# A change to a kernel

A Trainium2 kernel in Tile. Each change is traced through the code before it is run; then its result is given, and at the end why.

## The inputs

From the reference program:

~~~python
kernel_name = 'mk_decoder_preln_d2_seqx_r8_1fea44'
~~~

The reference program's inputs, by name, type and shape:

~~~text
x: float32 [4, 256, 256]
ctx_1024: float32 [4, 256, 128]
L0_attn_Wq: float32 [256, 256]
L0_attn_Wk: float32 [64, 256]
L0_attn_Wv: float32 [64, 256]
L0_attn_Wo: float32 [256, 256]
L0_xattn_in_proj_w: float32 [256, 128]
L0_xattn_conv_w: float32 [256, 1, 4]
L0_xattn_conv_b: float32 [256]
L0_xattn_x_proj_w: float32 [40, 256]
L0_xattn_dt_proj_w: float32 [256, 8]
L0_xattn_dt_proj_b: float32 [256]
L0_xattn_A_log: float32 [256, 16]
L0_xattn_D: float32 [256]
L0_ffn_gate_w: float32 [704, 256]
L0_ffn_up_w: float32 [704, 256]
L0_ffn_down_w: float32 [256, 704]
L0_ffn_gate_s: float32 [704]
L0_ffn_up_s: float32 [704]
L0_ffn_down_s: float32 [256]
L1_attn_w_qkv: float32 [3072, 256]
L1_attn_w_o: float32 [256, 2048]
L1_attn_qn_g: float32 [128]
L1_attn_qn_b: float32 [128]
L1_attn_kn_g: float32 [128]
L1_attn_kn_b: float32 [128]
L1_xattn_in_proj_w: float32 [256, 128]
L1_xattn_conv_w: float32 [256, 4]
L1_xattn_conv_b: float32 [256]
L1_xattn_x_proj_w: float32 [40, 256]
L1_xattn_dt_proj_w: float32 [256, 8]
L1_xattn_dt_proj_b: float32 [256]
L1_xattn_A_log: float32 [256, 16]
L1_xattn_D: float32 [256]
L1_ffn_Wr: float32 [32, 256]
L1_ffn_br: float32 [32]
L1_ffn_W1: float32 [32, 128, 256]
L1_ffn_W2: float32 [32, 256, 128]
L1_ffn_Ws1: float32 [256, 256]
L1_ffn_Ws2: float32 [256, 256]
~~~

## The kernel

This version passes the check below. Parts that the changes do not touch are left out, as marked.

~~~python
import math
from contextlib import ExitStack
import concourse.bass as bass
import concourse.tile as tile
from concourse import mybir
from concourse.masks import make_identity
from concourse._compat import with_exitstack
F32 = mybir.dt.float32
AF = mybir.ActivationFunctionType
ALU = mybir.AluOpType
AX = mybir.AxisListType
P = 128
B, S, HID = 4, 256, 256
NT = B * S // P
TOK = B * S
M_CONVW, M_CONVB, M_DTB, M_D, M_ALOG, M_COLS = 0, 8, 10, 12, 14, 46
P_GATES, P_UPS, P_COLS = 2 * M_COLS, 2 * M_COLS + 6, 2 * M_COLS + 12
R_DOWNS, R_BR, R_QG, R_QB, R_KG, R_KB, R_COLS = 0, 256, 288, 416, 544, 672, 800
C_COS0, C_SIN0, C_MASK0, C_COS1, C_SIN1, C_MASK1, C_COLS = 0, 64, 128, 512, 768, 1024, 1408
INTER = 704
NIC = 6
NH1, NKV1, D1 = 16, 4, 128
NE, EM = 32, 128
NEG = -1.0e30
SOFTCAP = 30.0
E_LOW = math.exp(-SOFTCAP)
@with_exitstack
def decoder_kernel(
    ctx: ExitStack,
    tc: tile.TileContext,
# ... lines 31 to 54 left out
):
    nc = tc.nc
    mm = nc.tensor.matmul
    cpool = ctx.enter_context(tc.tile_pool(name="cpool", bufs=1))
    small = ctx.enter_context(tc.tile_pool(name="small", bufs=4))
    work = ctx.enter_context(tc.tile_pool(name="work", bufs=2))
    psum = []
    def ps():
        return psum[-1].tile([P, 512], F32, tag="ps", name="ps")
    x = cpool.tile([P, NT, HID], F32, name="x")
    x_tok = x_in.rearrange("(t p) d -> p t d", p=P)
    cst = cpool.tile([P, C_COLS], F32, name="cst")
    par = cpool.tile([P, P_COLS], F32, name="par")
    row = cpool.tile([P, R_COLS], F32, name="row")
    ctxT = cpool.tile([P, TOK], F32, name="ctxT")
    wqkv1 = cpool.tile([P, 2, 3072], F32, name="wqkv1")
    mw = []
    for l in range(2):
        mw.append(
            (
                cpool.tile([P, 256], F32, name=f"inproj{l}"),
                cpool.tile([P, 2, 40], F32, name=f"xproj{l}"),
                cpool.tile([8, 256], F32, name=f"dtproj{l}"),
            )
        )
    ident = cpool.tile([P, P], F32, name="ident")
    make_identity(nc, ident)
    nhalf = cpool.tile([P, 24], F32, name="nhalf")
    nc.gpsimd.memset(nhalf, -0.5)
    dpool = ctx.enter_context(tc.tile_pool(name="dpool", bufs=1, space=bass.MemoryType.DRAM))
# ... lines 85 to 90 left out
        for dst, s in zip(mw[l], src):
            nc.scalar.dma_start(out=dst, in_=s)
    nc.scalar.dma_start(out=row, in_=rows.to_broadcast([P, R_COLS]))
    def ln_stats(srcs):
        n = len(srcs)
        mv = small.tile([P, n, 2], F32, tag="ln_mv", name="ln_mv")
        for i, s in enumerate(srcs):
            st = small.tile([P, 6], F32, tag="ln_st", name="ln_st")
            nc.vector.bn_stats(st, s)
            nc.vector.bn_aggr(mv[:, i, :], st)
        rs = small.tile([P, n], F32, tag="ln_rs", name="ln_rs")
        nc.vector.tensor_scalar(rs, mv[:, :, 1], 1e-5, None, ALU.add)
        nc.gpsimd.tensor_tensor(rs, rs, nhalf[:, 0:n], ALU.pow)
        return mv, rs
    def ln_transposed(b, dst):
        mv, rs = ln_stats([x[:, 2 * b + c, :] for c in range(2)])
        pt = ps()
        for c in range(2):
            xn = work.tile([P, HID], F32, tag="xn", name="xn")
            nc.vector.tensor_scalar(
                xn, x[:, 2 * b + c, :], mv[:, c, 0:1], rs[:, c : c + 1], ALU.subtract, ALU.mult
            )
            for f in range(2):
                nc.tensor.transpose(
                    pt[:, f * 256 + c * P : f * 256 + (c + 1) * P], xn[:, f * P : (f + 1) * P], ident
                )
        nc.scalar.copy(dst, pt.rearrange("p (f t) -> p f t", f=2))
    front = ctx.enter_context(tc.tile_pool(name="front", bufs=1))
    scan = ctx.enter_context(tc.tile_pool(name="scan", bufs=3))
    y_of = {}
    def tmp(name):
        return front.tile([P, 2 * (S + 3)], F32, tag="tmp", name=name, bufs=4)
    def mamba_front(l, bp):
        inproj, xproj, dtproj = mw[l]
        o = l * M_COLS
        cols = slice(bp * 512, (bp + 1) * 512)
        u = front.tile([P, 2, 512], F32, tag="u", name="u")
        dt = front.tile([P, 2, 512], F32, tag="dt", name="dt", bufs=2)
        du = front.tile([P, 2, 512], F32, tag="du", name="du", bufs=2)
        y = front.tile([P, 2, 512], F32, tag="y", name="y", bufs=2)
        xdbl = front.tile([40, 512], F32, tag="xdbl", name="xdbl")
        negA = front.tile([P, 32], F32, tag="negA", name="negA", bufs=2)
        bc = dpool.tile([32, 512], F32, name=f"bc{l}{bp}")
        for c in range(2):
            xp = tmp("xp").rearrange("p (b t) -> p b t", b=2)
            nc.gpsimd.memset(xp[:, :, 0:3], 0.0)
            pi = ps()
            mm(pi, lhsT=inproj[:, c * P : (c + 1) * P], rhs=ctxT[:, cols], start=True, stop=True)
            nc.scalar.copy(xp[:, :, 3 : S + 3], pi.rearrange("p (b t) -> p b t", b=2))
            cv = tmp("cv")[:, 0:512].rearrange("p (b t) -> p b t", b=2)
            w = o + M_CONVW + 4 * c
# ... lines 142 to 152 left out
        px = ps()
        for c in range(2):
            mm(px[0:40, :], lhsT=xproj[:, c, :], rhs=u[:, c, :], start=(c == 0), stop=(c == 1))
        nc.scalar.copy(xdbl, px[0:40, :])
        nc.sync.dma_start(out=bc, in_=xdbl[8:40, :])
        nc.scalar.activation(negA, par[:, o + M_ALOG : o + M_ALOG + 32], AF.Exp)
        nc.vector.tensor_scalar(negA, negA, 1e-25, -1.0, ALU.max, ALU.mult)
        parts = []
        for c in range(2):
            bias = par[:, o + M_DTB + c : o + M_DTB + c + 1]
            pd = ps()
            mm(pd, lhsT=dtproj[:, c * P : (c + 1) * P], rhs=xdbl[0:8, :], start=True, stop=True)
            e, e1 = tmp("sp_e")[:, 0:512], tmp("sp_e1")[:, 0:512]
            nc.scalar.activation(e, pd, AF.Abs, bias=bias)
            nc.scalar.activation(dt[:, c, :], pd, AF.Relu, bias=bias)
            nc.scalar.activation(e, e, AF.Exp, scale=-1.0)
            nc.vector.tensor_scalar(e1, e, 1.0, None, ALU.add)
            parts.append((c, e, e1))
        for c, e, e1 in parts:
# ... lines 172 to 180 left out
            )
        y_of[l, bp] = y
        return dt, du, y, negA, bc
    def mamba_scan(parts, psd):
        dt, du, y, negA, bc = parts
        for n in range(16):
            bt = scan.tile([P, 512], F32, tag="bt", name="bt")
            ct = scan.tile([P, 512], F32, tag="ct", name="ct")
            for dst, r in ((bt, n), (ct, 16 + n)):
                nc.sync.dma_start(out=dst, in_=bc[r : r + 1, :].to_broadcast([P, 512]))
            for c in range(2):
                a = c * 16 + n
                h = psd.tile([P, 512], F32, tag="h", name="h")
                nc.scalar.activation(h, dt[:, c, :], AF.Exp, scale=negA[:, a : a + 1])
                db = scan.tile([P, 512], F32, tag="db", name="db")
                nc.gpsimd.tensor_mul(db, bt, du[:, c, :])
                nc.vector.tensor_tensor_scan(h, h, db, 0.0, ALU.mult, ALU.add)
                hc = scan.tile([P, 512], F32, tag="hc", name="hc", bufs=2)
                nc.vector.tensor_mul(hc, h, ct)
                nc.gpsimd.tensor_add(y[:, c, :], y[:, c, :], hc)
            yield
    def run(gen, steps=99):
        for _ in range(steps):
            if next(gen, "end") == "end":
                break
    def mamba_gate(l, b):
        mv, rs = ln_stats([x[:, 2 * b + c, :] for c in range(2)])
        nb = small.tile([P, 2], F32, tag="g_nb", name="g_nb")
        nc.vector.scalar_tensor_tensor(nb, mv[:, :, 0], -1.0, rs, ALU.mult, ALU.mult)
        pt = ps()
        for c in range(2):
            sz = work.tile([P, S], F32, tag="sz", name="sz")
            nc.scalar.activation(
                sz, x[:, 2 * b + c, :], AF.Silu, bias=nb[:, c : c + 1], scale=rs[:, c : c + 1]
            )
            yg = work.tile([P, S], F32, tag="yg", name="yg")
            nc.gpsimd.tensor_mul(yg, y_of[l, b // 2][:, c, (b % 2) * S : (b % 2 + 1) * S], sz)
            for lh in range(2):
                nc.tensor.transpose(
                    pt[:, lh * 256 + c * P : lh * 256 + (c + 1) * P],
                    yg[:, lh * P : (lh + 1) * P],
                    ident,
                )
        xb = x[:, 2 * b : 2 * b + 2, :]
        nc.vector.tensor_add(xb, xb, pt.rearrange("p (t d) -> p t d", t=2))
    stage_a = ctx.enter_context(ExitStack())
    psum_a = [
        stage_a.enter_context(tc.tile_pool(name=n, bufs=k, space=bass.MemoryType.PSUM))
        for n, k in (("psp", 5), ("psd", 3))
    ]
    psum.append(psum_a[0])
    with ExitStack() as ph:
        wp = ph.enter_context(tc.tile_pool(name="a0w", bufs=1))
        ap = ph.enter_context(tc.tile_pool(name="a0", bufs=2))
        wqkv0 = wp.tile([P, 2, 384], F32, name="wqkv0")
        nc.sync.dma_start(out=wqkv0, in_=wqkv0_in)
        wo0 = wp.tile([P, 2, HID], F32, name="wo0")
        nc.sync.dma_start(out=wo0, in_=wo0_in)
        e_low = wp.tile([P, P], F32, name="e_low")
        nc.gpsimd.memset(e_low, E_LOW)
        far = wp.tile([P, 384], F32, name="far")
        nc.vector.tensor_scalar(far, cst[:, C_MASK0 : C_MASK0 + 384], 1.0, 500.0, ALU.subtract, ALU.mult)
        def attention0(b):
            xnT = work.tile([P, 2, S], F32, tag="xnT", name="xnT")
            ln_transposed(b, xnT)
            r = ap.tile([P, 2, 12, 32], F32, tag="r", name="r")
            rr = ap.tile([P, 2, 10, 32], F32, tag="rr", name="rr")
            for c in range(2):
                pq = ps()
                for f in range(2):
                    mm(
                        pq[:, 0:384],
                        lhsT=xnT[:, f, c * P : (c + 1) * P],
                        rhs=wqkv0[:, f, :],
# ... lines 255 to 271 left out
            mean = small.tile([P, 24], F32, tag="a0_mean", name="a0_mean")
# ... lines 273 to 276 left out
            sq = ap.tile([P, 24, 32], F32, tag="sq", name="sq")
            nc.scalar.activation(sq, rf, AF.Square)
            rs = small.tile([P, 2, 12], F32, tag="a0_rs", name="a0_rs")
# ... lines 280 to 283 left out
            qn = ap.tile([P, 2, 8, 32], F32, tag="qn", name="qn")
            krep = ap.tile([P, 2, 2, 4, 32], F32, tag="krep", name="krep")
            vn = ap.tile([P, 2, 2, 33], F32, tag="vn", name="vn")
# ... lines 287 to 293 left out
            qkT = ap.tile([P, 4, S], F32, tag="qkT", name="qkT")
            for c in range(2):
                nc.vector.tensor_mul(
                    krep[:, c],
                    r[:, c, 8:10, :].unsqueeze(2).to_broadcast([P, 2, 4, 32]),
                    rs[:, c, 8:10].unsqueeze(2).unsqueeze(3).to_broadcast([P, 2, 4, 32]),
                )
                pt = ps()
                for g in range(2):
                    nc.tensor.transpose(
                        pt[:, g * P : (g + 1) * P],
                        qn[:, c, 4 * g : 4 * g + 4, :].rearrange("p h d -> p (h d)"),
                        ident,
# ... lines 307 to 315 left out
            at = ap.tile([P, 2, 8, 32], F32, tag="at", name="at")
            for g in range(2):
                pr = ap.tile([P, 4, 384], F32, tag="pr", name="pr")
                for j in range(4):
                    hp = slice(32 * j, 32 * j + 32)
                    psc = ps()
                    mm(psc[:, 0:384], lhsT=ident, rhs=far, start=True, stop=False)
                    mm(psc[:, 0:256], lhsT=qkT[hp, 2 + g, 0:P], rhs=qkT[hp, g, :], start=False, stop=False)
                    mm(
                        psc[:, 256:384],
                        lhsT=qkT[hp, 2 + g, P:256],
# ... lines 327 to 330 left out
                    nc.scalar.activation(
                        pr[:, j, :], psc[:, 0:384], AF.Tanh, scale=256.0 / (math.sqrt(32.0) * SOFTCAP)
                    )
                nc.scalar.activation(pr, pr, AF.Exp, scale=SOFTCAP)
                po = ps()
                po4 = po[:, 0:264].rearrange("p (c j d) -> p c j d", c=2, j=4)
                mm(
                    po4[:, 0],
                    lhsT=e_low,
# ... lines 340 to 348 left out
                rden = small.tile([P, 2, 4], F32, tag="rden", name="rden")
                nc.vector.reciprocal(rden, po4[:, :, :, 32])
                nc.vector.tensor_mul(
                    at[:, :, 4 * g : 4 * g + 4, :],
                    po4[:, :, :, 0:32],
                    rden.unsqueeze(3).to_broadcast([P, 2, 4, 32]),
                )
            attnT = ap.tile([P, 2, S], F32, tag="attnT", name="attnT")
            pt = ps()
            for g in range(2):
                for c in range(2):
                    k = 2 * g + c
                    nc.tensor.transpose(
                        pt[:, k * P : (k + 1) * P],
                        at[:, c, 4 * g : 4 * g + 4, :].rearrange("p h d -> p (h d)"),
                        ident,
                    )
            nc.scalar.copy(attnT, pt.rearrange("p (g t) -> p g t", g=2))
            pout = ps()
            for c in range(2):
                for g in range(2):
                    mm(
                        pout[:, c * 256 : (c + 1) * 256],
                        lhsT=attnT[:, g, c * P : (c + 1) * P],
# ... lines 373 to 376 left out
            xb = x[:, 2 * b : 2 * b + 2, :]
            nc.vector.tensor_add(xb, xb, pout.rearrange("p (t d) -> p t d", t=2))
        s00 = mamba_scan(mamba_front(0, 0), psum_a[1])
        attention0(0)
        attention0(1)
        s01 = mamba_scan(mamba_front(0, 1), psum_a[1])
        attention0(2)
        attention0(3)
        run(s00)
    nc.sync.dma_start(out=wqkv1, in_=wqkv1_in)
    wh = wqkv1[:, :, 0 : 20 * D1].rearrange("p f (h d) -> p f h d", d=D1)
    wmean = cpool.tile([P, 2, 20], F32, name="wmean")
# ... lines 389 to 392 left out
    with ExitStack() as ph:
        wp = ph.enter_context(tc.tile_pool(name="f0w", bufs=1))
        fp = ph.enter_context(tc.tile_pool(name="f0", bufs=2))
        gw = wp.tile([P, 2, INTER], F32, name="gw")
        nc.sync.dma_start(out=gw, in_=gate_in)
        uw = wp.tile([P, 2, INTER], F32, name="uw")
        nc.sync.dma_start(out=uw, in_=up_in)
        dw = wp.tile([P, NIC, HID], F32, name="dw")
        nc.sync.dma_start(out=dw, in_=down_in)
        for hf in range(2):
            if hf == 1:
                run(s01)
            xnT = wp.tile([P, 2, 512], F32, tag="f_xnT", name="f_xnT")
            for bb in range(2):
                mamba_gate(0, 2 * hf + bb)
                ln_transposed(2 * hf + bb, xnT[:, :, bb * S : (bb + 1) * S])
            hT = wp.tile([P, NIC, 512], F32, tag="hT", name="hT")
            for ic in range(NIC):
                m = min(P, INTER - ic * P)
                pg, pu = ps(), ps()
                for dst, w in ((pg, gw), (pu, uw)):
                    for f in range(2):
                        mm(
                            dst[0:m, :],
                            lhsT=w[:, f, ic * P : ic * P + m],
# ... lines 418 to 421 left out
                sg = fp.tile([P, 512], F32, tag="sg", name="sg")
# ... lines 423 to 425 left out
                nc.vector.scalar_tensor_tensor(
# ... lines 427 to 430 left out
                    ALU.mult,
                    ALU.mult,
                )
            for t in range(4):
                pd = ps()
                for ic in range(NIC):
                    m = min(P, INTER - ic * P)
                    mm(
                        pd[:, 0:HID],
                        lhsT=hT[0:m, ic, t * P : (t + 1) * P],
# ... lines 441 to 444 left out
                dn = fp.tile([P, HID], F32, tag="dn", name="dn")
                nc.vector.tensor_mul(dn, pd[:, 0:HID], row[:, R_DOWNS : R_DOWNS + HID])
                nc.gpsimd.tensor_add(x[:, 4 * hf + t, :], x[:, 4 * hf + t, :], dn)
    scans = [mamba_front(1, bp) for bp in range(2)]
    psum.pop()
    stage_a.close()
    with ExitStack() as ph:
        wp = ph.enter_context(tc.tile_pool(name="a1w", bufs=1))
        ap = ph.enter_context(tc.tile_pool(name="a1", bufs=2))
        ps_q, ps_g, psd = [
            ph.enter_context(tc.tile_pool(name=n, bufs=k, space=bass.MemoryType.PSUM))
            for n, k in (("ps_q", 2), ("ps_g", 4), ("psd1", 2))
        ]
        psum.append(ps_g)
        scans = [mamba_scan(p, psd) for p in scans]
        wo1 = wp.tile([P, NH1, HID], F32, name="wo1")
        nc.sync.dma_start(out=wo1, in_=wo1_in)
        tabs = []
        for gcol, bcol in ((R_QG, R_QB), (R_KG, R_KB)):
            g_ = row[:, gcol : gcol + D1]
            b_ = row[:, bcol : bcol + D1]
            cg = wp.tile([P, 2, D1], F32, name=f"cg{gcol}")
            sg = wp.tile([P, 2, D1], F32, name=f"sg{gcol}")
            bt = wp.tile([P, 2, D1], F32, name=f"bt{gcol}")
            bs = wp.tile([P, 2, D1], F32, name=f"bs{gcol}")
# ... lines 470 to 484 left out
        btT = wp.tile([P, S], F32, name="btT")
        ptb = ps()
        for c in range(2):
            nc.tensor.transpose(ptb[:, c * P : (c + 1) * P], tabs[0][2][:, c, :], ident)
        nc.vector.tensor_scalar(btT, ptb[:, 0:S], qks, None, ALU.mult)
        def rsqrt(ss, scale):
            v = small.tile([P, 2, 4], F32, tag="rq", name="rq")
            nc.vector.tensor_scalar(v, ss, 1.0 / D1 / scale**2, 1e-5 / scale**2, ALU.mult, ALU.add)
            nc.gpsimd.tensor_tensor(v, v, nhalf[:, 0:8].rearrange("p (c h) -> p c h", c=2), ALU.pow)
            return v
        def project(xnT, c, ch):
            pq = ps_q.tile([P, 512], F32, tag="pq", name="pq")
            for f in range(2):
                mm(
                    pq,
                    lhsT=xnT[:, f, c * P : (c + 1) * P],
                    rhs=wqkv1[:, f, ch * 512 : (ch + 1) * 512],
                    start=(f == 0),
                    stop=(f == 1),
                )
            return pq
        def rotate(xnT, c, ch, ss):
            cg, sg, _ = tabs[ch == 4]
            pq = project(xnT, c, ch)
            sq = ap.tile([P, 512], F32, tag="sq", name="sq", bufs=1)
            nc.scalar.activation(sq, pq, AF.Square)
            qr = ap.tile([P, 4, D1], F32, tag="qr", name="qr", bufs=2)
            qs = ap.tile([P, 4, D1], F32, tag="qs", name="qs", bufs=1)
            nc.vector.tensor_mul(
                qr,
                pq.rearrange("p (h d) -> p h d", h=4),
                cg[:, c, :].unsqueeze(1).to_broadcast([P, 4, D1]),
            )
            nc.vector.tensor_mul(
                qs.rearrange("p h (two d) -> p h two d", two=2),
                pq.rearrange("p (h two d) -> p h two d", h=4, two=2)[:, :, ::-1, :],
                sg[:, c, :].rearrange("p (two d) -> p two d", two=2).unsqueeze(1).to_broadcast([P, 4, 2, 64]),
            )
            nc.vector.tensor_reduce(ss, sq.rearrange("p (h d) -> p h d", h=4), AX.X, ALU.add)
            nc.vector.tensor_add(qr, qr, qs)
            return qr
        def transposed(qr, c, dst):
            pt = ps()
            for i in range(4):
                nc.tensor.transpose(pt[:, i * P : (i + 1) * P], qr[:, i, :], ident)
            nc.scalar.copy(dst[:, :, c * P : (c + 1) * P], pt.rearrange("p (h t) -> p h t", h=4))
        def queries(xnT, g, qT):
            ss = small.tile([P, 2, 4], F32, tag="qss", name="qss")
            for c in range(2):
                transposed(rotate(xnT, c, g, ss[:, c, :]), c, qT)
            return rsqrt(ss, qks)
        def keys_values(b):
            xnT = work.tile([P, 2, S], F32, tag="xnT", name="xnT")
            ln_transposed(b, xnT)
            kT = ap.tile([P, NKV1, S], F32, tag="kT", name="kT")
            ss = small.tile([P, 2, 4], F32, tag="qss", name="qss")
            krs = [rotate(xnT, c, 4, ss[:, c, :]) for c in range(2)]
            rk = rsqrt(ss, 1.0)
            for c in range(2):
                for i in range(4):
                    nc.vector.scalar_tensor_tensor(
                        krs[c][:, i, :], krs[c][:, i, :], rk[:, c, i : i + 1], tabs[1][2][:, c, :],
                        ALU.mult, ALU.add,
                    )
                transposed(krs[c], c, kT)
            e = ap.tile([P, NKV1, 384], F32, tag="e", name="e", bufs=1)
            pe = ps()
            mm(pe, lhsT=btT[:, 0:P], rhs=kT[:, :, 0:P], start=True, stop=True)
            nc.vector.tensor_add(
                e[:, :, 0:P],
                pe.rearrange("p (g k) -> p g k", g=4),
                mask1[:, 0:P].unsqueeze(1).to_broadcast([P, 4, P]),
            )
            for gp in range(2):
                pe = ps()
                mm(pe, lhsT=btT[:, P:256], rhs=kT[:, 2 * gp : 2 * gp + 2, :], start=True, stop=True)
                nc.vector.tensor_add(
                    e[:, 2 * gp : 2 * gp + 2, P:384],
                    pe.rearrange("p (g k) -> p g k", g=2),
                    mask1[:, P:384].unsqueeze(1).to_broadcast([P, 2, 256]),
                )
            return xnT, kT, e
        def values(xnT):
            vt = ap.tile([P, 2, NKV1 * D1], F32, tag="vt", name="vt", bufs=1)
            for c in range(2):
                nc.scalar.copy(vt[:, c, :], project(xnT, c, 5))
            return vt
        def scores(qT, rq, kT, e):
            sc = ap.tile([P, 4, 384], F32, tag="sc", name="sc")
            p0 = ps()
            for j in range(4):
                mm(p0[:, j * P : (j + 1) * P], lhsT=qT[:, j, 0:P], rhs=kT[:, 0:P], start=True, stop=True)
            for j in range(4):
                nc.vector.scalar_tensor_tensor(
                    sc[:, j, 0:P], p0[:, j * P : (j + 1) * P], rq[:, 0, j : j + 1], e[:, 0:P],
                    ALU.mult, ALU.add,
                )
            for jp in range(2):
                p1 = ps()
                for j in range(2):
                    mm(
                        p1[:, j * 256 : (j + 1) * 256],
                        lhsT=qT[:, 2 * jp + j, P:256],
                        rhs=kT,
                        start=True,
                        stop=True,
                    )
                for j in range(2):
                    h = 2 * jp + j
                    nc.vector.scalar_tensor_tensor(
                        sc[:, h, P:384], p1[:, j * 256 : (j + 1) * 256], rq[:, 1, h : h + 1], e[:, P:384],
                        ALU.mult, ALU.add,
                    )
            nm = small.tile([P, 2, 4], F32, tag="nm", name="nm")
            nc.vector.tensor_reduce(nm[:, 0, :], sc[:, :, 0:P], AX.X, ALU.max, negate=True)
            nc.vector.tensor_reduce(nm[:, 1, :], sc[:, :, P:384], AX.X, ALU.max, negate=True)
            rsum = small.tile([P, 2, 4], F32, tag="rsum", name="rsum")
            for j in range(4):
                for qc, part in ((0, sc[:, j, 0:P]), (1, sc[:, j, P:384])):
                    nc.scalar.activation(
                        part, part, AF.Exp, bias=nm[:, qc, j : j + 1], accum_out=rsum[:, qc, j : j + 1]
                    )
            nc.vector.reciprocal(rsum, rsum)
            for qc, part, w in ((0, sc[:, :, 0:P], P), (1, sc[:, :, P:384], 256)):
                nc.gpsimd.tensor_mul(part, part, rsum[:, qc, :].unsqueeze(2).to_broadcast([P, 4, w]))
            return sc
        def weighted(sc, vt, g, oT):
            vcols = slice(g * D1, (g + 1) * D1)
            pTb = ap.tile([P, 4, P], F32, tag="pTb", name="pTb", bufs=1)
            pt = ps()
            for j in range(4):
                nc.tensor.transpose(pt[:, j * P : (j + 1) * P], sc[:, j, 256:384], ident)
            nc.scalar.copy(pTb.rearrange("p j q -> p (j q)"), pt)
            for jp in range(2):
                pTa = ap.tile([P, 2, 2, P], F32, tag="pTa", name="pTa")
                pt = ps()
                for j in range(2):
                    for qc in range(2):
                        k = 2 * j + qc
                        nc.tensor.transpose(
                            pt[:, k * P : (k + 1) * P], sc[:, 2 * jp + j, qc * P : (qc + 1) * P], ident
                        )
                nc.scalar.copy(pTa.rearrange("p j c q -> p (j c q)"), pt)
                po = ps()
                mm(po, lhsT=vt[:, 0, vcols], rhs=pTa.rearrange("p j c q -> p (j c q)"), start=True, stop=False)
                mm(
                    po.rearrange("p (j c q) -> p j c q", j=2, c=2)[:, :, 1, :],
                    lhsT=vt[:, 1, vcols],
                    rhs=pTb[:, 2 * jp : 2 * jp + 2, :],
                    start=False,
                    stop=True,
                )
                nc.scalar.copy(oT[:, 2 * jp : 2 * jp + 2, :], po.rearrange("p (j q) -> p j q", j=2))
        def project_out(b, gp, oTs):
            pout = ps()
            for c in range(2):
                for h in range(8):
                    mm(
                        pout[:, c * 256 : (c + 1) * 256],
                        lhsT=oTs[h // 4][:, h % 4, c * P : (c + 1) * P],
                        rhs=wo1[:, 8 * gp + h, :],
                        start=(h == 0),
                        stop=(h == 7),
                    )
            xb = x[:, 2 * b : 2 * b + 2, :]
            nc.vector.tensor_add(xb, xb, pout.rearrange("p (t d) -> p t d", t=2))
        queued, scored, oTs, vts = [], [], [], []
        def finish():
            b, g, sc, xnT = scored.pop(0)
            if g == 0:
                vts[:] = [values(xnT)]
            vt = vts[0]
            oTs.append(ap.tile([P, 4, S], F32, tag="oT", name="oT", bufs=2))
            weighted(sc, vt, g, oTs[-1])
            if g % 2 == 1:
                project_out(b, g // 2, oTs)
                oTs.clear()
            if b % 2 == 1 and g == NKV1 - 1:
                run(scans[b // 2])
                mamba_gate(1, b - 1)
                mamba_gate(1, b)
        def score():
            b, g, qT, rq, kT, xnT, e = queued.pop(0)
            scored.append((b, g, scores(qT, rq, kT[:, g, :], e[:, g, :]), xnT))
        for b in range(B):
            xnT, kT, e = keys_values(b)
            for g in range(NKV1):
                qT = ap.tile([P, 4, S], F32, tag="qT", name="qT", bufs=2)
                rq = queries(xnT, g, qT)
                queued.append((b, g, qT, rq, kT, xnT, e))
                if len(queued) > 1:
                    score()
                if len(scored) > 1:
                    finish()
                run(scans[b // 2], 2)
        score()
        while scored:
            finish()
        psum.pop()
    with ExitStack() as ph:
        ew = ph.enter_context(tc.tile_pool(name="ew", bufs=2))
        wp = ph.enter_context(tc.tile_pool(name="moew", bufs=1))
        tp = ph.enter_context(tc.tile_pool(name="moet", bufs=4))
        ps_h = ph.enter_context(tc.tile_pool(name="ps_h", bufs=3, space=bass.MemoryType.PSUM))
        ps_e = ph.enter_context(tc.tile_pool(name="ps_e", bufs=5, space=bass.MemoryType.PSUM))
        psum.append(ps_e)
        EG = 4
        def expert_weights(eg):
            w1 = ew.tile([P, EG, 2, EM], F32, tag="w1", name="w1")
            nc.sync.dma_start(out=w1, in_=w1_in[:, eg * EG : (eg + 1) * EG])
            w2 = ew.tile([P, EG, HID], F32, tag="w2", name="w2")
            nc.sync.dma_start(out=w2, in_=w2_in[:, eg * EG : (eg + 1) * EG])
            return w1, w2
        wr = wp.tile([P, 2, NE], F32, name="wr")
        nc.sync.dma_start(out=wr, in_=wr_in)
        ws1 = wp.tile([P, 2, 2, EM], F32, name="ws1")
        nc.sync.dma_start(out=ws1, in_=ws1_in)
        ws2 = wp.tile([P, 2, HID], F32, name="ws2")
        nc.sync.dma_start(out=ws2, in_=ws2_in)
        xnT = wp.tile([P, 2, TOK], F32, name="moe_xnT")
        acc = wp.tile([P, NT, HID], F32, name="acc")
        gate = wp.tile([P, NT, NE], F32, name="gate")
        sig = wp.tile([P, NT, NE], F32, name="sig")
        for b in range(B):
            ln_transposed(b, xnT[:, :, b * S : (b + 1) * S])
        pr = ps()
# ... lines 711 to 727 left out
        hi = wp.tile([P, 3, NT * 8], F32, name="hi")
        lo = wp.tile([P, 3, NT * 8], F32, name="lo")
# ... lines 730 to 736 left out
        gsel = wp.tile([P, NT, 12], F32, name="gsel")
# ... lines 738 to 743 left out
        esel = wp.tile([P, NT, NE + 2], F32, name="esel")
        nc.vector.memset(esel, 8.0)
        top = wp.tile([P, NT, 8], F32, name="top")
        gm = wp.tile([P, NT, 12], F32, name="gm")
# ... lines 748 to 757 left out
        etop = wp.tile([P, NT, 8], F32, name="etop")
        em = wp.tile([P, NT, NE + 2], F32, name="em")
# ... lines 760 to 765 left out
        gs = wp.tile([P, NT], F32, name="gs")
# ... lines 767 to 771 left out
        def hidden(w1, hf):
            ph_ = ps_h.tile([P, 512], F32, tag="ph", name="ph")
            for f in range(2):
                mm(
                    ph_,
                    lhsT=w1[:, f, :],
                    rhs=xnT[:, f, hf * 512 : (hf + 1) * 512],
                    start=(f == 0),
                    stop=(f == 1),
                )
            hr = tp.tile([P, 512], F32, tag="hr", name="hr")
            nc.scalar.activation(hr, ph_, AF.Relu)
            hT = tp.tile([P, 512], F32, tag="hT1", name="hT1")
            nc.gpsimd.tensor_mul(hT, hr, hr)
            return hT
        for hf in range(2):
            hs = [hidden(ws1[:, j], hf) for j in range(2)]
            for t2 in range(2):
                po = ps()
# ... lines 791 to 803 left out
        def experts_out(e, w2, hf, hT):
            for t2 in range(2):
                po = ps()
                for t in range(2):
                    tl = 2 * t2 + t
                    mm(
                        po[:, t * 256 : (t + 1) * 256],
                        lhsT=hT[:, tl * P : (tl + 1) * P],
                        rhs=w2,
                        start=True,
                        stop=True,
                    )
                for t in range(2):
                    tl = 4 * hf + 2 * t2 + t
                    nc.vector.scalar_tensor_tensor(
                        acc[:, tl, :],
                        po[:, t * 256 : (t + 1) * 256],
                        gate[:, tl, e : e + 1],
                        acc[:, tl, :],
                        ALU.mult,
                        ALU.add,
                    )
        waiting = []
        for eg in range(NE // EG):
            w1, w2 = expert_weights(eg)
            for i in range(EG):
                for hf in range(2):
                    waiting.append((eg * EG + i, w2[:, i, :], hf, hidden(w1[:, i], hf)))
                    if len(waiting) > 2:
                        experts_out(*waiting.pop(0))
        for step in waiting:
            experts_out(*step)
        out_tok = out.rearrange("(t p) d -> p t d", p=P)
        for b in range(B):
            tl = slice(2 * b, 2 * b + 2)
            nc.gpsimd.tensor_add(acc[:, tl, :], acc[:, tl, :], x[:, tl, :])
            nc.sync.dma_start(out=out_tok[:, tl, :], in_=acc[:, tl, :])
def _constants():
    import numpy as np
    f32 = np.float32
# ... lines 844 to 862 left out
def kernel(**inputs):
# ... lines 864 to 867 left out
    f32 = np.float32
    def chunks(w):
        k, n = w.shape
        return w.reshape(k // P, P, n).transpose(1, 0, 2)
    def percol(v):
        return chunks(v.reshape(v.shape[0], -1)).reshape(P, -1)
    def pad768(v):
        o = np.zeros((NIC * P,) + v.shape[1:], f32)
        o[: v.shape[0]] = v
        return o
# ... lines 878 to 925 left out
    args = [
        nc.dram_tensor(n, v.shape, mybir.dt.from_np(v.dtype), kind="ExternalInput").ap()
        for n, v in arrays.items()
    ]
    args.append(nc.dram_tensor("out_dram", (TOK, HID), F32, kind="ExternalOutput").ap())
# ... lines 931 to 935 left out
~~~

## The check

Each version is built for the chip and then run in the instruction-level simulator with its race detector on. The run must end, and the outputs must be finite and agree with the reference within bounds. A version can fail by a data race, a semaphore race, a deadlock, NaN or inf, wrong values, a read of memory that it has not written, or a refusal by the build. The simulator fills memory that was never written with NaN and refuses most reads of bytes that still belong to an earlier tile. Tile gives a tile its slot at its first write; tiles of one tag take their slots in the order in which the code first writes them, while other ready work may be reordered; a deadlock over slots is found when the kernel is built.

## Change 1, to the kernel above

~~~diff
--- before.py
+++ after.py
@@ -58,9 +58,13 @@
     cpool = ctx.enter_context(tc.tile_pool(name="cpool", bufs=1))
     small = ctx.enter_context(tc.tile_pool(name="small", bufs=4))
     work = ctx.enter_context(tc.tile_pool(name="work", bufs=2))
-    psum = []
-    def ps():
-        return psum[-1].tile([P, 512], F32, tag="ps", name="ps")
+    def ps(pool):
+        return pool.tile([P, 512], F32, tag="ps", name="ps")
+    def psum_pools(stack, **bufs):
+        return [
+            stack.enter_context(tc.tile_pool(name=n, bufs=k, space=bass.MemoryType.PSUM))
+            for n, k in bufs.items()
+        ]
     x = cpool.tile([P, NT, HID], F32, name="x")
     x_tok = x_in.rearrange("(t p) d -> p t d", p=P)
     cst = cpool.tile([P, C_COLS], F32, name="cst")
@@ -102,9 +106,9 @@
         nc.vector.tensor_scalar(rs, mv[:, :, 1], 1e-5, None, ALU.add)
         nc.gpsimd.tensor_tensor(rs, rs, nhalf[:, 0:n], ALU.pow)
         return mv, rs
-    def ln_transposed(b, dst):
+    def ln_transposed(b, dst, pool):
         mv, rs = ln_stats([x[:, 2 * b + c, :] for c in range(2)])
-        pt = ps()
+        pt = ps(pool)
         for c in range(2):
             xn = work.tile([P, HID], F32, tag="xn", name="xn")
             nc.vector.tensor_scalar(
@@ -120,7 +124,7 @@
     y_of = {}
     def tmp(name):
         return front.tile([P, 2 * (S + 3)], F32, tag="tmp", name=name, bufs=4)
-    def mamba_front(l, bp):
+    def mamba_front(l, bp, pool):
         inproj, xproj, dtproj = mw[l]
         o = l * M_COLS
         cols = slice(bp * 512, (bp + 1) * 512)
@@ -134,7 +138,7 @@
         for c in range(2):
             xp = tmp("xp").rearrange("p (b t) -> p b t", b=2)
             nc.gpsimd.memset(xp[:, :, 0:3], 0.0)
-            pi = ps()
+            pi = ps(pool)
             mm(pi, lhsT=inproj[:, c * P : (c + 1) * P], rhs=ctxT[:, cols], start=True, stop=True)
             nc.scalar.copy(xp[:, :, 3 : S + 3], pi.rearrange("p (b t) -> p b t", b=2))
             cv = tmp("cv")[:, 0:512].rearrange("p (b t) -> p b t", b=2)
@@ -150,7 +154,7 @@
                 AF.Silu,
                 bias=par[:, o + M_CONVB + c : o + M_CONVB + c + 1],
             )
-        px = ps()
+        px = ps(pool)
         for c in range(2):
             mm(px[0:40, :], lhsT=xproj[:, c, :], rhs=u[:, c, :], start=(c == 0), stop=(c == 1))
         nc.scalar.copy(xdbl, px[0:40, :])
@@ -160,7 +164,7 @@
         parts = []
         for c in range(2):
             bias = par[:, o + M_DTB + c : o + M_DTB + c + 1]
-            pd = ps()
+            pd = ps(pool)
             mm(pd, lhsT=dtproj[:, c * P : (c + 1) * P], rhs=xdbl[0:8, :], start=True, stop=True)
             e, e1 = tmp("sp_e")[:, 0:512], tmp("sp_e1")[:, 0:512]
             nc.scalar.activation(e, pd, AF.Abs, bias=bias)
@@ -181,33 +185,46 @@
             )
         y_of[l, bp] = y
         return dt, du, y, negA, bc
-    def mamba_scan(parts, psd):
+    def mamba_scan(parts, psd, psy=None):
         dt, du, y, negA, bc = parts
-        for n in range(16):
-            bt = scan.tile([P, 512], F32, tag="bt", name="bt")
-            ct = scan.tile([P, 512], F32, tag="ct", name="ct")
-            for dst, r in ((bt, n), (ct, 16 + n)):
-                nc.sync.dma_start(out=dst, in_=bc[r : r + 1, :].to_broadcast([P, 512]))
-            for c in range(2):
-                a = c * 16 + n
-                h = psd.tile([P, 512], F32, tag="h", name="h")
-                nc.scalar.activation(h, dt[:, c, :], AF.Exp, scale=negA[:, a : a + 1])
-                db = scan.tile([P, 512], F32, tag="db", name="db")
-                nc.gpsimd.tensor_mul(db, bt, du[:, c, :])
-                nc.vector.tensor_tensor_scan(h, h, db, 0.0, ALU.mult, ALU.add)
-                hc = scan.tile([P, 512], F32, tag="hc", name="hc", bufs=2)
-                nc.vector.tensor_mul(hc, h, ct)
-                nc.gpsimd.tensor_add(y[:, c, :], y[:, c, :], hc)
-            yield
+        def row_of(r, name):
+            t_ = scan.tile([P, 512], F32, tag=name, name=name)
+            nc.sync.dma_start(out=t_, in_=bc[r : r + 1, :].to_broadcast([P, 512]))
+            return t_
+        def state(n, c, bt, ct):
+            a = c * 16 + n
+            h = psd.tile([P, 512], F32, tag="h", name="h")
+            nc.scalar.activation(h, dt[:, c, :], AF.Exp, scale=negA[:, a : a + 1])
+            db = scan.tile([P, 512], F32, tag="db", name="db")
+            nc.gpsimd.tensor_mul(db, bt, du[:, c, :])
+            nc.vector.tensor_tensor_scan(h, h, db, 0.0, ALU.mult, ALU.add)
+            hc = scan.tile([P, 512], F32, tag="hc", name="hc", bufs=2)
+            nc.vector.tensor_mul(hc, h, ct)
+            return hc
+        if psy is None:
+            for n in range(16):
+                bt, ct = row_of(n, "bt"), row_of(16 + n, "ct")
+                for c in range(2):
+                    nc.gpsimd.tensor_add(y[:, c, :], y[:, c, :], state(n, c, bt, ct))
+                yield
+            return
+        for c in range(2):
+            yp = ps(psy)
+            for n in range(16):
+                hc = state(n, c, row_of(n, "bt"), row_of(16 + n, "ct"))
+                mm(yp, lhsT=ident, rhs=hc, start=(n == 0), stop=(n == 15))
+                if n % 2 == 1:
+                    yield
+            nc.vector.tensor_add(y[:, c, :], y[:, c, :], yp)
     def run(gen, steps=99):
         for _ in range(steps):
             if next(gen, "end") == "end":
                 break
-    def mamba_gate(l, b):
+    def mamba_gate(l, b, pool):
         mv, rs = ln_stats([x[:, 2 * b + c, :] for c in range(2)])
         nb = small.tile([P, 2], F32, tag="g_nb", name="g_nb")
         nc.vector.scalar_tensor_tensor(nb, mv[:, :, 0], -1.0, rs, ALU.mult, ALU.mult)
-        pt = ps()
+        pt = ps(pool)
         for c in range(2):
             sz = work.tile([P, S], F32, tag="sz", name="sz")
             nc.scalar.activation(
@@ -224,11 +241,7 @@
         xb = x[:, 2 * b : 2 * b + 2, :]
         nc.vector.tensor_add(xb, xb, pt.rearrange("p (t d) -> p t d", t=2))
     stage_a = ctx.enter_context(ExitStack())
-    psum_a = [
-        stage_a.enter_context(tc.tile_pool(name=n, bufs=k, space=bass.MemoryType.PSUM))
-        for n, k in (("psp", 5), ("psd", 3))
-    ]
-    psum.append(psum_a[0])
+    pa, pb, pc, psd, psy = psum_pools(stage_a, pa=2, pb=2, pc=1, psd=2, psy=1)
     with ExitStack() as ph:
         wp = ph.enter_context(tc.tile_pool(name="a0w", bufs=1))
         ap = ph.enter_context(tc.tile_pool(name="a0", bufs=2))
@@ -242,11 +255,11 @@
         nc.vector.tensor_scalar(far, cst[:, C_MASK0 : C_MASK0 + 384], 1.0, 500.0, ALU.subtract, ALU.mult)
         def attention0(b):
             xnT = work.tile([P, 2, S], F32, tag="xnT", name="xnT")
-            ln_transposed(b, xnT)
+            ln_transposed(b, xnT, pa)
             r = ap.tile([P, 2, 12, 32], F32, tag="r", name="r")
             rr = ap.tile([P, 2, 10, 32], F32, tag="rr", name="rr")
             for c in range(2):
-                pq = ps()
+                pq = ps(pa)
                 for f in range(2):
                     mm(
                         pq[:, 0:384],
@@ -298,7 +311,7 @@
                     r[:, c, 8:10, :].unsqueeze(2).to_broadcast([P, 2, 4, 32]),
                     rs[:, c, 8:10].unsqueeze(2).unsqueeze(3).to_broadcast([P, 2, 4, 32]),
                 )
-                pt = ps()
+                pt = ps(pa)
                 for g in range(2):
                     nc.tensor.transpose(
                         pt[:, g * P : (g + 1) * P],
@@ -318,7 +331,7 @@
                 pr = ap.tile([P, 4, 384], F32, tag="pr", name="pr")
                 for j in range(4):
                     hp = slice(32 * j, 32 * j + 32)
-                    psc = ps()
+                    psc = ps(pb)
                     mm(psc[:, 0:384], lhsT=ident, rhs=far, start=True, stop=False)
                     mm(psc[:, 0:256], lhsT=qkT[hp, 2 + g, 0:P], rhs=qkT[hp, g, :], start=False, stop=False)
                     mm(
@@ -332,7 +345,7 @@
                         pr[:, j, :], psc[:, 0:384], AF.Tanh, scale=256.0 / (math.sqrt(32.0) * SOFTCAP)
                     )
                 nc.scalar.activation(pr, pr, AF.Exp, scale=SOFTCAP)
-                po = ps()
+                po = ps(pc)
                 po4 = po[:, 0:264].rearrange("p (c j d) -> p c j d", c=2, j=4)
                 mm(
                     po4[:, 0],
@@ -354,7 +367,7 @@
                     rden.unsqueeze(3).to_broadcast([P, 2, 4, 32]),
                 )
             attnT = ap.tile([P, 2, S], F32, tag="attnT", name="attnT")
-            pt = ps()
+            pt = ps(pc)
             for g in range(2):
                 for c in range(2):
                     k = 2 * g + c
@@ -364,7 +377,7 @@
                         ident,
                     )
             nc.scalar.copy(attnT, pt.rearrange("p (g t) -> p g t", g=2))
-            pout = ps()
+            pout = ps(pc)
             for c in range(2):
                 for g in range(2):
                     mm(
@@ -376,13 +389,14 @@
                     )
             xb = x[:, 2 * b : 2 * b + 2, :]
             nc.vector.tensor_add(xb, xb, pout.rearrange("p (t d) -> p t d", t=2))
-        s00 = mamba_scan(mamba_front(0, 0), psum_a[1])
+        s00, s01 = [mamba_scan(mamba_front(0, bp, pa), psd, psy) for bp in range(2)]
         attention0(0)
+        run(s00, 4)
         attention0(1)
-        s01 = mamba_scan(mamba_front(0, 1), psum_a[1])
+        run(s00)
         attention0(2)
+        run(s01, 4)
         attention0(3)
-        run(s00)
     nc.sync.dma_start(out=wqkv1, in_=wqkv1_in)
     wh = wqkv1[:, :, 0 : 20 * D1].rearrange("p f (h d) -> p f h d", d=D1)
     wmean = cpool.tile([P, 2, 20], F32, name="wmean")
@@ -404,12 +418,12 @@
                 run(s01)
             xnT = wp.tile([P, 2, 512], F32, tag="f_xnT", name="f_xnT")
             for bb in range(2):
-                mamba_gate(0, 2 * hf + bb)
-                ln_transposed(2 * hf + bb, xnT[:, :, bb * S : (bb + 1) * S])
+                mamba_gate(0, 2 * hf + bb, pc)
+                ln_transposed(2 * hf + bb, xnT[:, :, bb * S : (bb + 1) * S], pc)
             hT = wp.tile([P, NIC, 512], F32, tag="hT", name="hT")
             for ic in range(NIC):
                 m = min(P, INTER - ic * P)
-                pg, pu = ps(), ps()
+                pg, pu = ps(pb), ps(pb)
                 for dst, w in ((pg, gw), (pu, uw)):
                     for f in range(2):
                         mm(
@@ -432,7 +446,7 @@
                     ALU.mult,
                 )
             for t in range(4):
-                pd = ps()
+                pd = ps(pa)
                 for ic in range(NIC):
                     m = min(P, INTER - ic * P)
                     mm(
@@ -445,17 +459,12 @@
                 dn = fp.tile([P, HID], F32, tag="dn", name="dn")
                 nc.vector.tensor_mul(dn, pd[:, 0:HID], row[:, R_DOWNS : R_DOWNS + HID])
                 nc.gpsimd.tensor_add(x[:, 4 * hf + t, :], x[:, 4 * hf + t, :], dn)
-    scans = [mamba_front(1, bp) for bp in range(2)]
-    psum.pop()
+    scans = [mamba_front(1, bp, pc) for bp in range(2)]
     stage_a.close()
     with ExitStack() as ph:
         wp = ph.enter_context(tc.tile_pool(name="a1w", bufs=1))
         ap = ph.enter_context(tc.tile_pool(name="a1", bufs=2))
-        ps_q, ps_g, psd = [
-            ph.enter_context(tc.tile_pool(name=n, bufs=k, space=bass.MemoryType.PSUM))
-            for n, k in (("ps_q", 2), ("ps_g", 4), ("psd1", 2))
-        ]
-        psum.append(ps_g)
+        ps_q, ps_s, ps_t, ps_o, psd = psum_pools(ph, ps_q=2, ps_s=1, ps_t=2, ps_o=1, psd1=2)
         scans = [mamba_scan(p, psd) for p in scans]
         wo1 = wp.tile([P, NH1, HID], F32, name="wo1")
         nc.sync.dma_start(out=wo1, in_=wo1_in)
@@ -483,7 +492,7 @@
         mask1 = cst[:, C_MASK1 : C_MASK1 + 384]
         qks = 1.0 / math.sqrt(D1)
         btT = wp.tile([P, S], F32, name="btT")
-        ptb = ps()
+        ptb = ps(ps_t)
         for c in range(2):
             nc.tensor.transpose(ptb[:, c * P : (c + 1) * P], tabs[0][2][:, c, :], ident)
         nc.vector.tensor_scalar(btT, ptb[:, 0:S], qks, None, ALU.mult)
@@ -493,7 +502,7 @@
             nc.gpsimd.tensor_tensor(v, v, nhalf[:, 0:8].rearrange("p (c h) -> p c h", c=2), ALU.pow)
             return v
         def project(xnT, c, ch):
-            pq = ps_q.tile([P, 512], F32, tag="pq", name="pq")
+            pq = ps(ps_q)
             for f in range(2):
                 mm(
                     pq,
@@ -524,7 +533,7 @@
             nc.vector.tensor_add(qr, qr, qs)
             return qr
         def transposed(qr, c, dst):
-            pt = ps()
+            pt = ps(ps_t)
             for i in range(4):
                 nc.tensor.transpose(pt[:, i * P : (i + 1) * P], qr[:, i, :], ident)
             nc.scalar.copy(dst[:, :, c * P : (c + 1) * P], pt.rearrange("p (h t) -> p h t", h=4))
@@ -535,7 +544,7 @@
             return rsqrt(ss, qks)
         def keys_values(b):
             xnT = work.tile([P, 2, S], F32, tag="xnT", name="xnT")
-            ln_transposed(b, xnT)
+            ln_transposed(b, xnT, ps_t)
             kT = ap.tile([P, NKV1, S], F32, tag="kT", name="kT")
             ss = small.tile([P, 2, 4], F32, tag="qss", name="qss")
             krs = [rotate(xnT, c, 4, ss[:, c, :]) for c in range(2)]
@@ -547,8 +556,10 @@
                         ALU.mult, ALU.add,
                     )
                 transposed(krs[c], c, kT)
+            return xnT, kT
+        def offsets(kT):
             e = ap.tile([P, NKV1, 384], F32, tag="e", name="e", bufs=1)
-            pe = ps()
+            pe = ps(ps_s)
             mm(pe, lhsT=btT[:, 0:P], rhs=kT[:, :, 0:P], start=True, stop=True)
             nc.vector.tensor_add(
                 e[:, :, 0:P],
@@ -556,14 +567,14 @@
                 mask1[:, 0:P].unsqueeze(1).to_broadcast([P, 4, P]),
             )
             for gp in range(2):
-                pe = ps()
+                pe = ps(ps_s)
                 mm(pe, lhsT=btT[:, P:256], rhs=kT[:, 2 * gp : 2 * gp + 2, :], start=True, stop=True)
                 nc.vector.tensor_add(
                     e[:, 2 * gp : 2 * gp + 2, P:384],
                     pe.rearrange("p (g k) -> p g k", g=2),
                     mask1[:, P:384].unsqueeze(1).to_broadcast([P, 2, 256]),
                 )
-            return xnT, kT, e
+            return e
         def values(xnT):
             vt = ap.tile([P, 2, NKV1 * D1], F32, tag="vt", name="vt", bufs=1)
             for c in range(2):
@@ -571,7 +582,7 @@
             return vt
         def scores(qT, rq, kT, e):
             sc = ap.tile([P, 4, 384], F32, tag="sc", name="sc")
-            p0 = ps()
+            p0 = ps(ps_s)
             for j in range(4):
                 mm(p0[:, j * P : (j + 1) * P], lhsT=qT[:, j, 0:P], rhs=kT[:, 0:P], start=True, stop=True)
             for j in range(4):
@@ -580,7 +591,7 @@
                     ALU.mult, ALU.add,
                 )
             for jp in range(2):
-                p1 = ps()
+                p1 = ps(ps_s)
                 for j in range(2):
                     mm(
                         p1[:, j * 256 : (j + 1) * 256],
@@ -611,13 +622,13 @@
         def weighted(sc, vt, g, oT):
             vcols = slice(g * D1, (g + 1) * D1)
             pTb = ap.tile([P, 4, P], F32, tag="pTb", name="pTb", bufs=1)
-            pt = ps()
+            pt = ps(ps_t)
             for j in range(4):
                 nc.tensor.transpose(pt[:, j * P : (j + 1) * P], sc[:, j, 256:384], ident)
             nc.scalar.copy(pTb.rearrange("p j q -> p (j q)"), pt)
             for jp in range(2):
                 pTa = ap.tile([P, 2, 2, P], F32, tag="pTa", name="pTa")
-                pt = ps()
+                pt = ps(ps_t)
                 for j in range(2):
                     for qc in range(2):
                         k = 2 * j + qc
@@ -625,7 +636,7 @@
                             pt[:, k * P : (k + 1) * P], sc[:, 2 * jp + j, qc * P : (qc + 1) * P], ident
                         )
                 nc.scalar.copy(pTa.rearrange("p j c q -> p (j c q)"), pt)
-                po = ps()
+                po = ps(ps_o)
                 mm(po, lhsT=vt[:, 0, vcols], rhs=pTa.rearrange("p j c q -> p (j c q)"), start=True, stop=False)
                 mm(
                     po.rearrange("p (j c q) -> p j c q", j=2, c=2)[:, :, 1, :],
@@ -636,7 +647,7 @@
                 )
                 nc.scalar.copy(oT[:, 2 * jp : 2 * jp + 2, :], po.rearrange("p (j q) -> p j q", j=2))
         def project_out(b, gp, oTs):
-            pout = ps()
+            pout = ps(ps_o)
             for c in range(2):
                 for h in range(8):
                     mm(
@@ -648,7 +659,7 @@
                     )
             xb = x[:, 2 * b : 2 * b + 2, :]
             nc.vector.tensor_add(xb, xb, pout.rearrange("p (t d) -> p t d", t=2))
-        queued, scored, oTs, vts = [], [], [], []
+        queued, scored, oTs, vts, es = [], [], [], [], []
         def finish():
             b, g, sc, xnT = scored.pop(0)
             if g == 0:
@@ -661,17 +672,20 @@
                 oTs.clear()
             if b % 2 == 1 and g == NKV1 - 1:
                 run(scans[b // 2])
-                mamba_gate(1, b - 1)
-                mamba_gate(1, b)
+                mamba_gate(1, b - 1, ps_t)
+                mamba_gate(1, b, ps_t)
         def score():
-            b, g, qT, rq, kT, xnT, e = queued.pop(0)
+            b, g, qT, rq, kT, xnT = queued.pop(0)
+            if g == 0:
+                es[:] = [offsets(kT)]
+            e = es[0]
             scored.append((b, g, scores(qT, rq, kT[:, g, :], e[:, g, :]), xnT))
         for b in range(B):
-            xnT, kT, e = keys_values(b)
+            xnT, kT = keys_values(b)
             for g in range(NKV1):
                 qT = ap.tile([P, 4, S], F32, tag="qT", name="qT", bufs=2)
                 rq = queries(xnT, g, qT)
-                queued.append((b, g, qT, rq, kT, xnT, e))
+                queued.append((b, g, qT, rq, kT, xnT))
                 if len(queued) > 1:
                     score()
                 if len(scored) > 1:
@@ -680,14 +694,12 @@
         score()
         while scored:
             finish()
-        psum.pop()
     with ExitStack() as ph:
         ew = ph.enter_context(tc.tile_pool(name="ew", bufs=2))
         wp = ph.enter_context(tc.tile_pool(name="moew", bufs=1))
         tp = ph.enter_context(tc.tile_pool(name="moet", bufs=4))
         ps_h = ph.enter_context(tc.tile_pool(name="ps_h", bufs=3, space=bass.MemoryType.PSUM))
         ps_e = ph.enter_context(tc.tile_pool(name="ps_e", bufs=5, space=bass.MemoryType.PSUM))
-        psum.append(ps_e)
         EG = 4
         def expert_weights(eg):
             w1 = ew.tile([P, EG, 2, EM], F32, tag="w1", name="w1")
@@ -706,8 +718,8 @@
         gate = wp.tile([P, NT, NE], F32, name="gate")
         sig = wp.tile([P, NT, NE], F32, name="sig")
         for b in range(B):
-            ln_transposed(b, xnT[:, :, b * S : (b + 1) * S])
-        pr = ps()
+            ln_transposed(b, xnT[:, :, b * S : (b + 1) * S], ps_e)
+        pr = ps(ps_e)
         for t in range(NT):
             for f in range(2):
                 mm(
@@ -787,7 +799,7 @@
         for hf in range(2):
             hs = [hidden(ws1[:, j], hf) for j in range(2)]
             for t2 in range(2):
-                po = ps()
+                po = ps(ps_e)
                 for t in range(2):
                     for j in range(2):
                         mm(
@@ -803,7 +815,7 @@
                 )
         def experts_out(e, w2, hf, hT):
             for t2 in range(2):
-                po = ps()
+                po = ps(ps_e)
                 for t in range(2):
                     tl = 2 * t2 + t
                     mm(
~~~

### Trace

1. The hunks in order.
- `ps` now takes a pool, and `psum_pools` opens PSUM pools by name.
- `ln_transposed`, `mamba_front` and `mamba_gate` gain a `pool` argument.
- `mamba_scan` gains `psy`. With it the loops become c outer, n inner, and `hc` is summed in PSUM tile `yp`. Tags `bt`, `ct`, `db`, `hc`, `h` remain.
- Stage A pools are `pa=2, pb=2, pc=1, psd=2, psy=1`. Both layer-0 fronts come first, and `run` calls are spread between the attentions.
- The FFN takes `pb` for `pg, pu`, `pa` for `pd`, and `pc` for gate and norm. The layer-1 fronts use `pc`.
- The second attention uses `ps_q=2, ps_s=1, ps_t=2, ps_o=1, psd1=2`.
- `e` moves from `keys_values` to `offsets`, called in `score` at g == 0.
- The MoE calls name `ps_e`.

2. Bank totals. Each `[P, 512]` F32 tile is 2048 bytes per partition, one bank. Stage A: 2+2+1+2+1 = 8. Second attention: 2+1+2+1+2 = 8. MoE: 3+5 = 8. `stage_a.close()` still precedes the second set. The Trainium skill's PSUM page gives 8 banks, so all three sets fit exactly.

3. Names. Could a call still say `ps()`, or `psum[-1]`? The printed calls (`pi`, `px`, `pd`, `pq`, `pt`, `psc`, `po`, `pout`, `pg`/`pu`, `ptb`, `pe`, `p0`, `p1`, `pr`) each have a hunk. Both `psum.pop()` lines and every append go. `psd` is rebound later, but `mamba_scan` holds it as a parameter, so each scan keeps its own pool. Left-out lines of `mamba_front` and `attention0` cannot be inspected.

4. The layer-0 scan values. For c=0, n=0: rows 0 and 16 are fetched, `h = exp(dt*negA[:,0])`, `db = bt*du`, the scan runs, `hc = h*ct`, then `mm(yp, lhsT=ident, rhs=hc, start=True, stop=False)`. `ident.T @ hc` is `hc` itself, 128 by 512. At n=7, start and stop are both False and the row pair is 7 and 23. At n=15, `stop=True`. Column `a = c*16 + n` reaches 31 for c=1, inside `negA` of 32. The sum over n equals the old chain of adds, in another rounding order. `y` keeps what the front wrote and gains `yp` once per c.

5. Can another group spoil `yp` between yields? A `start=True` clears has_written bits over its whole bank, on the 32-partition quadrants that its output writes, by the PSUM page. `psy` has one slot, held by `yp` until its `tensor_add` has read it, and all other matmuls of stage A write other pools' banks. Attention groups between steps 4 and 5 of `s00` leave the bits of `yp` alone.

6. Operand rules. `nc.vector.tensor_add(y[:, c, :], y[:, c, :], yp)` has one PSUM input, allowed for VectorE. `hc` is in SBUF as TensorE's moving operand, 512 columns, within one bank. GpSimd still touches only `bt`, `du`, `db`, `y`, all SBUF.

7. Generator counts. There are 8 yields per c, 16 in all. `run(s00, 4)` emits n=0..7 of c=0. `run(s00)` resumes, finishes c=0 including the add placed after the last yield, then c=1, and ends. `run(s01, 4)` comes after that, so the `yp` order is s00 c0, s00 c1, s01 c0, s01 c1. Each earlier tile has its last reader before the next is written, so one slot cannot cycle. `run(s01)` at `hf == 1` precedes `mamba_gate(0, 2)`, and `mamba_gate(0, 0)` comes after s00 has ended. No gate reads a partial `y`.

8. Fronts moved together. `dt`, `du`, `y`, `negA` have `bufs=2` and two live sets. `u` and `xdbl` have one slot, but their printed readers lie in their own front. The scans read `bc` from DRAM, with a separate tile per `(l, bp)`. Layer-1 fronts need slots of layer 0, whose scans and gates were all emitted before them. That closes the third and fourth allocations.

9. One slot in `pc`. In `attention0`: po (g=0) is read by the reciprocal and multiply into `at`; then po (g=1); then `pt`, copied to `attnT`; then `pout`, added to `x`. No tile is needed after the next begins. `mamba_gate` fills `pt`, adds it to `x`, then `ln_transposed` takes the slot. In the layer-1 front, `pi` is copied to `xp`, `px` to `xdbl`, and `pd` is read by Abs and Relu before the next; `parts` carries `e, e1` and no PSUM tile.

10. `pa` and `pb`. `pg, pu` are both live, exactly two slots, with the next pair after the product into `hT`. `psc` ends at Tanh. In `attention0`, `pq` for two c values fits two slots even if both were held to the end of the loop. The evacuation lines of `pq` and `pt` are partly left out, so this rests on the visible order.

11. `psd` drops from 3 to 2. Each `h` is written by Exp, scanned, and read into `hc` before the next `state` call. Slot k is freed by work earlier in the code. `hc` with two slots is freed by the matmul in layer 0 and by the GpSimd add in layer 1.

12. Layer-1 branch. `nc.gpsimd.tensor_add(y[:, c, :], y[:, c, :], state(...))` evaluates `state` first, so the add is emitted after `hc` is written. `bt` and `ct` are fetched once per n and shared by both c. The arithmetic is unchanged.

13. `e` with `bufs=1`. At b=1, g=0 the queue holds (0,3) and (1,0); `score` pops (0,3), with g=3, and uses the old `es[0]`. At b=1, g=1 it pops (1,0) and calls `offsets(kT)` with that entry's `kT`. The final `score()` pops (3,3) with batch 3's `e`. Right batch each time, and the old `e` is fully read first. In `ps_s` the order is p1 of (0,3), then three `pe`, then `p0`: each is consumed before the next.

14. Other slots of that phase. Does a `ps_t` or `ps_o` tile wait on a later one? `weighted` copies `pt` to `pTb`, then each `pt` to `pTa`, and `po` to `oT` before the next `po` or `pout`. `kT` has two slots: batch b's first write needs batch b-2, whose last score was emitted in iteration b-1. `sc` k needs `sc` k-2, popped by `finish` before score k. `qT` g needs g-2, already scored. `xnT` b-2 had its `values` in `finish` long before. Emission order itself respects every slot, so no cycle follows.

15. Weighing. No fault was found. The riskiest new access is the matmul chain into `yp`, held open across yields; its own one-bank pool, `start=(n == 0)` and the add after n=15 close it. What remains is the left-out lines in `mamba_front` and `attention0`. The forecast is a pass.

Verdict before the run: it passes the check (chance of passing: 91 in 100).

### Result

The version passed the check.

## Why change 1 passed

A near version deadlocked:

~~~text
DeadlockException: Deadlock detected!
Tile e_2913 (needed by I-2916, InstTensorTensor from kernel.py::562) is waiting for a slot of tag 'e' (without tag= or offset=, a tile's tag is its name) of pool 'a1' (bufs=1); all of that tag's slots are held by e_2327.
Tile ps_2917 (needed by I-2918, InstMatmult from kernel.py::569) is waiting for a slot of tag 'ps' (without tag= or offset=, a tile's tag is its name) of pool 'ps_s' (bufs=1); all of that tag's slots are held by ps_2914.
[cut]
~~~

From that version to this one:

~~~diff
--- before.py
+++ after.py
@@ -557,4 +557,6 @@
                     )
                 transposed(krs[c], c, kT)
+            return xnT, kT
+        def offsets(kT):
             e = ap.tile([P, NKV1, 384], F32, tag="e", name="e", bufs=1)
             pe = ps(ps_s)
@@ -573,5 +575,5 @@
                     mask1[:, P:384].unsqueeze(1).to_broadcast([P, 2, 256]),
                 )
-            return xnT, kT, e
+            return e
         def values(xnT):
             vt = ap.tile([P, 2, NKV1 * D1], F32, tag="vt", name="vt", bufs=1)
@@ -658,5 +660,5 @@
             xb = x[:, 2 * b : 2 * b + 2, :]
             nc.vector.tensor_add(xb, xb, pout.rearrange("p (t d) -> p t d", t=2))
-        queued, scored, oTs, vts = [], [], [], []
+        queued, scored, oTs, vts, es = [], [], [], [], []
         def finish():
             b, g, sc, xnT = scored.pop(0)
@@ -674,12 +676,15 @@
                 mamba_gate(1, b, ps_t)
         def score():
-            b, g, qT, rq, kT, xnT, e = queued.pop(0)
+            b, g, qT, rq, kT, xnT = queued.pop(0)
+            if g == 0:
+                es[:] = [offsets(kT)]
+            e = es[0]
             scored.append((b, g, scores(qT, rq, kT[:, g, :], e[:, g, :]), xnT))
         for b in range(B):
-            xnT, kT, e = keys_values(b)
+            xnT, kT = keys_values(b)
             for g in range(NKV1):
                 qT = ap.tile([P, 4, S], F32, tag="qT", name="qT", bufs=2)
                 rq = queries(xnT, g, qT)
-                queued.append((b, g, qT, rq, kT, xnT, e))
+                queued.append((b, g, qT, rq, kT, xnT))
                 if len(queued) > 1:
                     score()
~~~

The tightest place is the single slot of tag `e` beside `ps_s=1`. Slots go to tiles of one tag in code order, by the rule given with the check.

In the near version `keys_values(b)` also wrote `e`. For the second batch this came before the `score()` that reads the old `e` for the last group of the batch before. The new `pe` took the only `ps_s` slot (ps_2914, likely this tile). Its reader, the `tensor_add` I-2916, waited for e_2327. The next `pe`, ps_2917, waited for ps_2914. The pending scores would free e_2327, but their `p0` comes later in the same `ps` tag, so the cycle closed; the message is cut before that link.

Here `if g == 0: es[:] = [offsets(kT)]` inside `score()` emits the new `e` and its three `pe` tiles only after the previous batch's last `p0` and `p1` tiles and their readers. `e = es[0]` then serves all four groups.

The original kernel also wrote `e` early with `bufs=1`. Its `ps_g` had 4 slots: three blocked `pe` tiles left one through which the query transposes and the old scores could pass.

The trace in hindsight. The forecast was right. Step 13 decided it: the queue still holds (0,3) when (1,0) is added, so `offsets` runs one trip later with the old `e` fully read, and `ps_s` sees p1, three `pe`, then `p0`. Step 6 is too narrow in saying that GpSimd touches only `bt`, `du`, `db` and `y`: the layer-1 `nc.gpsimd.tensor_add` also reads `hc`, which is in SBUF too, so its conclusion stands. Step 15 ranked the `yp` chain as the riskiest access, while the near run shows the order of `e` and `ps_s` was the fragile one; step 13 had already closed it. Steps 9 and 10 rested partly on left-out lines of `mamba_front` and `attention0`; the pass settles those doubts for the build and simulator. A run on a chip was not run.

To carry over. When a shared PSUM pool is split into pools of one slot, trace each single-slot SBUF tile that those PSUM tiles fill, and check that every reader of its previous holder, with the PSUM tiles those readers need, is emitted before the new fill begins.
